# A change to a kernel

A Trainium2 kernel in raw Bass. Each change is traced through the code before it is run; then its result is given, and at the end why.

## The inputs

From the reference program:

~~~python
kernel_name = 'mk_lm_tower_d1_tok_ids1024_r4_bf1a18'
~~~

The reference program's inputs, by name, type and shape:

~~~text
x: int32 [4, 1024]
L0_tok_emb_table: float32 [50257, 256]
L0_attn_norm1_w: float32 [256]
L0_attn_norm1_b: float32 [256]
L0_attn_wq: float32 [256, 256]
L0_attn_bq: float32 [256]
L0_attn_wk: float32 [256, 256]
L0_attn_bk: float32 [256]
L0_attn_wv: float32 [256, 256]
L0_attn_bv: float32 [256]
L0_attn_wg: float32 [256, 256]
L0_attn_bg: float32 [256]
L0_attn_wo: float32 [256, 256]
L0_attn_bo: float32 [256]
L0_attn_gn_w: float32 [256]
L0_attn_gn_b: float32 [256]
L0_attn_norm2_w: float32 [256]
L0_attn_norm2_b: float32 [256]
L0_attn_w_in: float32 [256, 1364]
L0_attn_b_in: float32 [1364]
L0_attn_w_out: float32 [682, 256]
L0_attn_b_out: float32 [256]
L0_ffn_gate_w: float32 [256, 32]
L0_ffn_gate_b: float32 [32]
L0_ffn_w1: float32 [32, 256, 1024]
L0_ffn_b1: float32 [32, 1024]
L0_ffn_w2: float32 [32, 1024, 256]
L0_ffn_b2: float32 [32, 256]
~~~

## The kernel

This version passes the check below. Parts that the changes do not touch are left out, as marked.

~~~python
import concourse.bass as bass
from concourse import mybir
from contextlib import ExitStack
import numpy as np
f32 = mybir.dt.float32
bf16 = mybir.dt.bfloat16
i32 = mybir.dt.int32
u32 = mybir.dt.uint32
ALU = mybir.AluOpType
ACT = mybir.ActivationFunctionType
AX = mybir.AxisListType
P = 128
B, S, D = 4, 1024, 256
T = B * S
KD = D // P
H, HD = 16, 16
J = 4
GT = J * P
G = T // GT
HID = 682
NH = -(-HID // P)
HW = [min(P, HID - n * P) for n in range(NH)]
E, F, C = 32, 1024, 308
MF = F // P
SP_ = 104
SJ = 3
CP = SP_ * SJ
ROW = D + 2
EPS = 1e-5
DUMP = CP
V_N1W, V_N1B, V_BQ, V_BK, V_BG, V_GNW, V_GNB, V_N2W, V_N2B = range(0, 18, 2)
V_BU = 18
V_BGL = V_BU + NH
V_ALL = V_BGL + NH
K_PE = 0
K_Q = K_PE + 8 * D
K_K = K_Q + KD * P
K_BD = K_K + KD * P
K_CAUSAL = K_BD + KD * P
K_ID = K_CAUSAL + P
K_STRICT = K_ID + P
K_IOTA = K_STRICT + P
K_TOK = K_IOTA + E
K_PAR = K_TOK + 8
K_ALL = K_PAR + 2
# ... lines 46 to 58 left out
    same = (p[:, None] // HD == p[None, :] // HD)
# ... lines 60 to 70 left out
def build(nc, idx, emb, consts, empty, vecs, rows, wq, wk, wv, wg, wo, w_in, w_out, gate_w, gate_b, w1, b1, w2, b2,
          out, xe):
    ctx = ExitStack()
    with ctx:
        def sb(name, shape, dt=f32):
            return ctx.enter_context(nc.sbuf_tensor(name, shape, dt))
        def sem(name):
            return ctx.enter_context(nc.semaphore(name))
        const = sb("const", [P, K_ALL])
        vec = sb("vec", [P, V_ALL])
        row = sb("row", [P, 3, D])
        gb = sb("gb", [P, E])
        Wq, Wk, Wv, Wg, Wo = (sb(n, [P, KD, D]) for n in ("Wq", "Wk", "Wv", "Wg", "Wo"))
        Win = sb("Win", [P, KD, 2 * HID])
        Wout = sb("Wout", [P, NH, D])
        Gw = sb("Gw", [P, KD, E])
        strict = sb("strict", [P, P], bf16)
        ones = sb("ones", [P, P], bf16)
        half = sb("half", [P, 64])
        euler = sb("euler", [P, J])
        emptyrow = sb("emptyrow", [SP_, SJ * ROW])
        B1 = sb("B1", [P, E, MF])
        B2 = sb("B2", [P, E, KD])
        pe_tab = const[:, K_PE:K_Q].rearrange("p (c d) -> p c d", d=D)
        q_tab = const[:, K_Q:K_K].rearrange("p (m n) -> p m n", m=KD)
        k_tab = const[:, K_K:K_BD].rearrange("p (m n) -> p m n", m=KD)
        bd_tab = const[:, K_BD:K_CAUSAL]
        causal = const[:, K_CAUSAL:K_ID]
        ident = const[:, K_ID:K_STRICT]
# ... lines 100 to 107 left out
        qT = sb("qT", [P, KD, GT])
        kT = sb("kT", [P, KD, GT])
        kX = sb("kX", [P, 2, KD, GT])
        gateT = sb("gateT", [P, KD, GT])
        v = sb("v", [P, J, D])
        ktok = sb("ktok", [P, J, D])
        sm = sb("sm", [P, J, 4, P])
        state = sb("state", [P, KD * P])
# ... lines 116 to 123 left out
        prodT = sb("prodT", [P, NH, GT])
# ... lines 125 to 140 left out
        def tiny(n):
            off[0] += n
            return small[:, off[0] - n:off[0]]
        st_h, st_2, st_3 = (tiny(24).rearrange("p (j n) -> p j n", j=J) for _ in range(3))
        mv_h, mv_2, mv_3 = (tiny(8).rearrange("p (j n) -> p j n", j=J) for _ in range(3))
        ve_h, r1, va_h, r2, ve_2, r_2, ve_3, r_3, dl, ed, den, wt1 = (tiny(J) for _ in range(12))
        gsum, gvar, grst = (tiny(64) for _ in range(3))
        pos, slf, over = (tiny(J * 2) for _ in range(3))
        W1 = [sb(f"W1{n}", [P, KD, F]) for n in range(2)]
        W2 = [sb(f"W2{n}", [P, MF, D]) for n in range(2)]
        xr = [kX[0:SP_, n, :, :].rearrange("p k n -> p (k n)")[:, 0:SJ * ROW].rearrange("p (j n) -> p j n", j=SJ)
              for n in range(2)]
        xeT = [t[:, :, 0:CP] for t in (qT, kT)]
        heT = prodT[:, :, :].rearrange("p n t -> p (n t)")[:, 0:MF * CP].rearrange("p (m c) -> p m c", m=MF)
        yT = v[:, :, :].rearrange("p j d -> p (j d)")[:, 0:KD * CP].rearrange("p (k c) -> p k c", k=KD)
        yw = ktok[0:SP_, 0:SJ, :]
        bank = [ctx.enter_context(nc.psum_tensor(f"bank{n}", [P, 512], f32)) for n in range(8)]
        in_small, in_w, in_ffn, in_moe, in_empty = (sem(n) for n in ("in_small", "in_w", "in_ffn", "in_moe", "in_empty"))
        consts_set = sem("consts_set")
# ... lines 160 to 168 left out
        v_full, v_taken = sem("v_full"), sem("v_taken")
# ... lines 170 to 189 left out
        oacc_set, slot_set, wt_set = sem("oacc_set"), sem("slot_set"), sem("wt_set")
        scattered = sem("scattered")
        bn = sem("bn")
        w1_in = [sem(f"w1_in{n}") for n in range(2)]
        w2_in = [sem(f"w2_in{n}") for n in range(2)]
        xr_in = [sem(f"xr_in{n}") for n in range(2)]
        xeT_full, xeT_taken = sem("xeT_full"), sem("xeT_taken")
        h1_full, h1_taken = sem("h1_full"), sem("h1_taken")
        y_full, y_taken = sem("y_full"), sem("y_taken")
        yt_full, yt_taken = sem("yt_full"), sem("yt_taken")
        added = sem("added")
        block = ctx.enter_context(nc.Block())
        def wait(eng, s, n):
            if isinstance(n, int) and n <= 0:
                return
            eng.wait_ge(s, n)
        def wait_apart(eng, s, n):
            wait(eng, s, n)
            if not isinstance(n, int):
                eng.sem_inc(passed, 1)
        def steps(eng, step):
            step(0, 0, True, False, True, 0)
            with eng.Fori(0, (G - 2) // 2) as i:
                for r in range(2):
                    step(i * 2 + (1 + r), (1 + r) % 2, True, True, True, i + r)
            step(G - 1, 1, True, True, False, G // 2 - 1)
            step(G, 0, False, True, False, G // 2)
        def experts(eng, part):
            part(0, 0, True, False, 1)
            part(1, 1, False, False, 1)
            with eng.Fori(0, (E - 4) // 2) as i:
                for r in range(2):
                    part(i * 2 + (2 + r), r, False, False, i + 2)
            part(E - 2, 0, False, False, E // 2)
            part(E - 1, 1, False, True, E // 2)
        @block.sync
        def _(sp):
            sp.dma_start(const[:, :], consts).then_inc(in_small, 16)
            sp.dma_start(vec[:, :], vecs).then_inc(in_small, 16)
            sp.dma_start(row[:, :, :], rows.partition_broadcast(P)).then_inc(in_small, 16)
            sp.dma_start(gb[:, :], gate_b.partition_broadcast(P)).then_inc(in_small, 16)
            sp.dma_start(Gw[:, :, :], gate_w.rearrange("(k p) n -> p k n", p=P)).then_inc(in_small, 16)
            for dst, src in ((Wq, wq), (Wk, wk), (Wg, wg), (Wv, wv), (Wo, wo)):
                sp.dma_start(dst[:, :, :], src.rearrange("(k p) n -> p k n", p=P)).then_inc(in_w, 16)
            sp.dma_start(Win[:, :, :], w_in.rearrange("(k p) n -> p k n", p=P)).then_inc(in_ffn, 16)
            full = HID // P
            sp.dma_start(Wout[:, 0:full, :], w_out[0:full * P, :].rearrange("(k p) n -> p k n", p=P)).then_inc(in_ffn, 16)
            sp.dma_start(Wout[0:HID - full * P, full, :], w_out[full * P:HID, :]).then_inc(in_ffn, 16)
            sp.dma_start(emptyrow[:, :], empty.rearrange("p j n -> p (j n)")).then_inc(in_empty, 16)
            sp.wait_ge(in_empty, 16)
            sp.dma_start(xe.rearrange("(e p j) n -> p e (j n)", e=E, p=SP_),
                         emptyrow[:, :].unsqueeze(1).to_broadcast([SP_, E, SJ * ROW])).then_inc(slots_empty, 16)
            sp.dma_start(B1[:, :, :], b1).then_inc(in_moe, 16)
            sp.dma_start(B2[:, :, :], b2).then_inc(in_moe, 16)
            for n in range(2):
                sp.dma_start(W1[n][:, :, :], w1[n]).then_inc(w1_in[n], 16)
                sp.dma_start(W2[n][:, :, :], w2[n]).then_inc(w2_in[n], 16)
            out_g = out[0:T, :].rearrange("(g j p) d -> g p j d", j=J, p=P)
            def step(s, par, first, second, ahead, seq):
                if second:
                    wait(sp, hf_set, 2 * s)
                    sp.dma_start(out_g[s - 1], hf[:, :, :]).then_inc(out_done, 16)
            steps(sp, step)
            sp.dma_start(out[T:T + DUMP, :].rearrange("(p j) d -> p (j d)", p=SP_), emptyrow[:, 0:SJ * D]).then_inc(out_done, 16)
            sp.wait_ge(scattered, 16 * 2 * J * G)
            xe_e = xe.rearrange("(e p j) n -> e p j n", e=E, p=SP_)
            def part(e, b, first, last, n):
                if first:
                    for x in range(2):
                        sp.dma_start(xr[x], xe_e[x]).then_inc(xr_in[x], 16)
                    return
                if last:
                    return
                wait(sp, y_full, 2 * e)
                sp.dma_start(W1[1 - b][:, :, :], w1[e + 1]).then_inc(w1_in[1 - b], 16)
                sp.dma_start(W2[1 - b][:, :, :], w2[e + 1]).then_inc(w2_in[1 - b], 16)
                wait(sp, added, 16 * SJ * e)
                sp.dma_start(xr[1 - b], xe_e[e + 1]).then_inc(xr_in[1 - b], 16)
            experts(sp, part)
            sp.wait_ge(out_done, 16 * (G + 1))
        @block.gpsimd
        def _(pool):
            pool.memset(half[:, :], -0.5).then_inc(consts_set, 1)
            pool.memset(euler[:, :], float(np.e)).then_inc(consts_set, 1)
            pool.memset(ones[:, :], 1.0).then_inc(consts_set, 1)
            pool.memset(oacc[:, :], 0.0).then_inc(consts_set, 1)
            pool.wait_ge(consts_set, 4)
            pool.wait_ge(in_small, 16 * 5)
            def gather(g):
                wait_apart(pool, h_set, g)
                pool.dma_start(idxg[:, :], idx[g]).then_inc(idx_in, 16)
                wait_apart(pool, idx_in, 16 * (g + 1))
                for j in range(J):
                    pool.indirect_dma_start(emb_in[:, j, :], None, emb,
                                            bass.IndirectOffsetOnAxis(ap=idxg[:, j:j + 1], axis=0)).then_inc(emb_landed, 16)
            def head(g, par):
                wait_apart(pool, emb_landed, 16 * J * (g + 1))
                pool.tensor_tensor(hres[par][:, :, :], emb_in[:, :, :], pe_tab[:, J * par:J * par + J, :],
                                   ALU.add).then_inc(h_set, 1)
            def head_roots(g, par):
                wait_apart(pool, stats_h, g + 1)
# ... lines 291 to 301 left out
            def a_plus_bo(g, par):
                wait_apart(pool, an_set, g + 1)
                pool.tensor_tensor(a[par][:, :, :], a[par][:, :, :],
                                   row[:, 1, :].unsqueeze(1).to_broadcast([P, J, D]), ALU.add).then_inc(abo_set, 1)
# ... lines 306 to 309 left out
            def step(s, par, first, second, ahead, seq):
                p = s - 1
                if ahead:
                    gather(s + 1)
                if second:
                    wait_apart(pool, wo_taken, 2 * s)
                    wait_apart(pool, out_done, 16 * p)
                    wait_apart(pool, xt_set, p)
                    pool.tensor_tensor(hf[:, :, :], hres[1 - par][:, :, :], a[1 - par][:, :, :], ALU.add).then_inc(hx_add, 1)
                    wait_apart(pool, hx_add, s)
                    pool.tensor_tensor(hf[:, :, :], hf[:, :, :], row[:, 2, :].unsqueeze(1).to_broadcast([P, J, D]),
                                       ALU.add).then_inc(hx_set, 1)
                if ahead:
                    head(s + 1, 1 - par)
                    head_roots(s + 1, 1 - par)
                if first:
                    for n in range(2):
                        if n == 1 and ahead:
                            a_plus_bo(s + 1, 1 - par)
                        wait_apart(pool, gvar_set, 2 * s + n + 1)
                        gv = gvar[:, 32 * n:32 * n + 32]
                        pool.tensor_scalar(gv, gv, 1.0 / HD, EPS, ALU.mult, ALU.add).then_inc(gve_set, 1)
                        wait_apart(pool, gve_set, 2 * s + n + 1)
                        pool.tensor_tensor(grst[:, 32 * n:32 * n + 32], gv, half[:, 0:32], ALU.pow).then_inc(grst_set, 1)
                if second:
                    wait_apart(pool, stats_3, s)
                    pool.tensor_scalar(ve_3, mv_3[:, :, 1], EPS, None, ALU.add).then_inc(ve_3_set, 1)
                    wait_apart(pool, ve_3_set, s)
                    pool.tensor_tensor(r_3, ve_3, half[:, 0:J], ALU.pow).then_inc(r_3_set, 1)
                    wait_apart(pool, dl_set, s)
                    pool.tensor_tensor(ed, euler[:, :], dl, ALU.pow).then_inc(ed_set, 1)
                if first:
                    wait_apart(pool, stats_2, s + 1)
                    pool.tensor_scalar(ve_2, mv_2[:, :, 1], EPS, None, ALU.add).then_inc(ve_2_set, 1)
                    wait_apart(pool, ve_2_set, s + 1)
                    pool.tensor_tensor(r_2, ve_2, half[:, 0:J], ALU.pow).then_inc(r_2_set, 1)
                if second:
                    if isinstance(s, int) and s == 1:
                        pass
                    pool.wait_ge(slots_empty, 16)
                    wait_apart(pool, slot_set, s)
                    wait_apart(pool, wt_set, s)
                    for j in range(J):
                        for k in range(2):
                            pool.indirect_dma_start(
                                xe, bass.IndirectOffsetOnAxis(ap=slot[:, 2 * j + k:2 * j + k + 1], axis=0),
                                pl[:, j, k, :], None, bounds_check=E * CP - 1, oob_is_err=False).then_inc(scattered, 16)
            steps(pool, step)
            def part(e, b, first, last, n):
                if first:
                    pool.wait_ge(out_done, 16 * (G + 1))
                wait_apart(pool, added, 16 * SJ * e)
                for j in range(SJ):
                    if j == 0:
                        wait_apart(pool, yt_taken, 2 * (e + 1))
                    pool.indirect_dma_start(
                        out, bass.IndirectOffsetOnAxis(ap=xr[b][:, j, D:D + 1].bitcast(i32), axis=0),
                        yw[:, j, :], None, compute_op=ALU.add).then_inc(added, 16)
            experts(pool, part)
            pool.wait_ge(added, 16 * SJ * E)
        @block.scalar
        def _(act):
            act.wait_ge(in_small, 16 * 5)
            def vcol(n):
                return vec[:, n:n + 1]
            def normed(g, par):
                wait(act, a_set, g + 1)
                wait(act, r2_set, g + 1)
                for j in range(J):
                    last = act.activation(an[:, j, :], a[par][:, j, :], ACT.Copy, scale=r2[:, j:j + 1])
                last.then_inc(an_set, 1)
            def xT(g):
                for k in range(KD):
                    wait(act, xT_full, KD * g + k + 1)
                    act.activation(xnT[:, k, :], bank[6 + k][:, :], ACT.Identity,
                                   scale=vcol(V_N1W + k), bias=vcol(V_N1B + k)).then_inc(xT_taken, 1)
            normed(0, 0)
            xT(0)
            def step(s, par, first, second, ahead, seq):
                p = s - 1
                def u(j):
                    if not second:
                        return
                    wait(act, u_full, NH * p + j + 1)
                    wait(act, prod_set, NH * p + max(j - 1, 0))
                    w = HW[j]
                    act.activation(su[0:w, j % 2, :], bank[4][0:w, :], ACT.Silu,
                                   bias=vec[0:w, V_BU + j:V_BU + j + 1]).then_inc(u_taken, 1)
                def take_ret(c):
                    if not first:
                        return
                    wait(act, ret_full, J * s + c + 1)
                    if c == 0:
                        wait(act, gn_set, 2 * s)
                    act.activation(ret[:, c, :], bank[6][:, 0:D], ACT.Copy).then_inc(ret_taken, 1)
                def squares(n):
                    if not first:
                        return
                    wait(act, xc_set, 2 * s + n + 1)
                    wait(act, gvar_set, 2 * s + n)
                    act.activation(sq[:, :, :], ret[:, 2 * n:2 * n + 2, :], ACT.Square).then_inc(sq_set, 1)
# ... lines 411 to 442 left out
                if first:
                    for m in range(KD):
                        wait(act, gnT_full, KD * s + m + 1)
                        act.activation(gnT[:, m, :], bank[m][:, :], ACT.Identity,
                                       scale=vcol(V_GNW + m), bias=vcol(V_GNB + m)).then_inc(gnT_taken, 1)
                if second:
                    for k in range(KD):
                        wait(act, xtT_full, KD * p + k + 1)
                        act.activation(xtT[:, k, :], bank[4 + k][:, :], ACT.Copy).then_inc(xtT_taken, 1)
                if ahead:
                    xT(s + 1)
            steps(act, step)
            act.wait_ge(in_moe, 32)
            def part(e, b, first, last, n):
                def take_x(e, b):
                    for k in range(KD):
                        wait(act, xeT_full, KD * e + k + 1)
                        act.activation(xeT[b][:, k, :], bank[4 + k][:, 0:CP], ACT.Copy).then_inc(xeT_taken, 1)
                if first:
                    take_x(0, 0)
                for m in range(MF):
                    wait(act, h1_full, MF * e + m + 1)
                    if m == 0:
                        wait(act, y_full, KD * e)
                    act.activation(heT[:, m, :], bank[m % 2][:, 0:CP], ACT.Gelu,
                                   bias=B1_e(act, e, m)).then_inc(h1_taken, 1)
                if not last:
                    take_x(e + 1, 1 - b)
            def B1_e(act, e, m):
                return B1[:, :, :].rearrange("p e m -> p (e m)")[:, bass.ds(e * MF + m, 1)]
            experts(act, part)
        @block.vector
        def _(dve):
            dve.wait_ge(in_small, 16 * 5)
            dve.tensor_copy(strict[:, :], const[:, K_STRICT:K_IOTA]).then_inc(strict_set, 1)
            dve.tensor_copy(tokf[:, :], tok0).then_inc(strict_set, 1)
            dve.wait_ge(consts_set, 4)
            def stats(x, st, mv, done, n_bn):
                for j in range(J):
                    last = dve.bn_stats(st[:, j, :], x[:, j, :])
                last.then_inc(bn, 1)
                wait_apart(dve, bn, n_bn)
                for j in range(J):
                    last = dve.bn_aggr(mv[:, j, :], st[:, j, :])
                last.then_inc(done, 1)
            def bn_count(s, first, second, ahead, which):
                n = 1 + (3 * s - 1 if not (isinstance(s, int) and s == 0) else 0)
                if isinstance(s, int) and s == G:
                    n = 1 + 3 * s - 2
                order = [ahead, second, first]
                return n + sum(order[:which + 1])
            def head_stats(g, par, n_bn):
                wait(dve, h_set, g + 1)
                stats(hres[par], st_h, mv_h, stats_h, n_bn)
            def head_norm(g, par):
                wait(dve, r1_set, g + 1)
                wait(dve, hx_add, g - 1)
                for j in range(J):
                    last = dve.tensor_scalar(a[par][:, j, :], hres[par][:, j, :], mv_h[:, j, 0:1], r1[:, j:j + 1],
                                             ALU.subtract, ALU.mult)
                last.then_inc(a_set, 1)
            head_stats(0, 0, 1)
            head_norm(0, 0)
            def step(s, par, first, second, ahead, seq):
                p = s - 1
                def glu(j):
                    if not second:
                        return
                    w = HW[j]
                    wait(dve, g_full, NH * p + j + 1)
                    wait(dve, u_taken, NH * p + j + 1)
                    dve.scalar_tensor_tensor(prodT[0:w, j, :], bank[5][0:w, :], vec[0:w, V_BGL + j:V_BGL + j + 1],
                                             su[0:w, j % 2, :], ALU.add, ALU.mult).then_inc(prod_set, 1)
                def mask(c):
                    if not first:
                        return
                    for q in range(4):
                        wait(dve, sc_full, 16 * s + 4 * c + q + 1)
                        dve.tensor_tensor(sm[:, q, :, :], bank[q][:, :].rearrange("p (h n) -> p h n", h=4),
                                          causal.unsqueeze(1).to_broadcast([P, 4, P]), ALU.mult).then_inc(sc_masked, 1)
                def next_state(c):
                    if not first:
                        return
                    wait(dve, kv_full, J * s + c + 1)
                    if par == 0 and c == 0:
                        dve.tensor_tensor(state[:, :], bank[7][:, 0:D], bd_tab, ALU.mult).then_inc(state_set, 1)
                        return
                    dve.tensor_tensor(stmp[:, :], bank[7][:, 0:D], state[:, :], ALU.add).then_inc(kv_added, 1)
                    dve.wait_ge(kv_added, seq * 7 + (4 * par + c))
                    dve.tensor_tensor(state[:, :], stmp[:, :], bd_tab, ALU.mult).then_inc(state_set, 1)
                def gn_mean(n):
                    if not first:
                        return
                    r4 = ret[:, 2 * n:2 * n + 2, :].rearrange("p j (h d) -> p (j h) d", h=H)
                    gs = gsum[:, 32 * n:32 * n + 32]
                    wait(dve, ret_taken, J * s + 2 * n + 2)
                    dve.tensor_reduce(gs, r4, AX.X, ALU.add).then_inc(gsum_set, 1)
                    wait(dve, gsum_set, 2 * s + n + 1)
                    dve.scalar_tensor_tensor(r4, gs.unsqueeze(2).to_broadcast([P, 32, HD]), -1.0 / HD, r4,
                                             ALU.mult, ALU.add).then_inc(xc_set, 1)
                def gn_var(n):
                    if not first:
                        return
                    wait(dve, sq_set, 2 * s + n + 1)
                    if n == 0:
                        wait(dve, grst_set, 2 * s)
                    dve.tensor_reduce(gvar[:, 32 * n:32 * n + 32],
                                      sq[:, :, :].rearrange("p j (h d) -> p (j h) d", h=H), AX.X, ALU.add).then_inc(gvar_set, 1)
                if first:
                    for n in range(4):
                        w, m = n // 2, n % 2
                        wait(dve, qk_full, 4 * s + n + 1)
                        dve.scalar_tensor_tensor(
# ... lines 556 to 558 left out
                            (q_tab, k_tab)[w][:, m, :].unsqueeze(1).to_broadcast([P, J, P]),
                            ALU.add, ALU.mult).then_inc(qk_taken, 1)
                    for i in range(2):
                        wait(dve, v_full, 2 * s + i + 1)
                        dve.tensor_tensor(v[:, 2 * i:2 * i + 2, :], bank[i][:, :].rearrange("p (j d) -> p j d", j=2),
                                          row[:, 0, :].unsqueeze(1).to_broadcast([P, 2, D]), ALU.add).then_inc(v_taken, 1)
                glu(0)
                mask(0)
                glu(1)
# ... lines 568 to 612 left out
                def residual(i):
                    if not first:
                        return
                    wait(dve, abo_set, s + 1)
                    wait(dve, wo_full, 2 * s + i + 1)
                    dve.tensor_tensor(a[par][:, 2 * i:2 * i + 2, :], bank[2 + i][:, :].rearrange("p (j d) -> p j d", j=2),
                                      a[par][:, 2 * i:2 * i + 2, :], ALU.add).then_inc(wo_taken, 1)
# ... lines 620 to 646 left out
                if second:
# ... lines 648 to 666 left out
                    dve.scalar_tensor_tensor(slf, idf[:, :, :].rearrange("p j k -> p (j k)"), float(CP), pos,
                                             ALU.mult, ALU.add).then_inc(route, 1)
                    dve.tensor_scalar(over, pos, float(C), 1e6, ALU.is_ge, ALU.mult).then_inc(route, 1)
                    dve.wait_ge(route, 7 * p + 7)
                    dve.tensor_tensor(slot[:, :], slf, over, ALU.add).then_inc(slot_set, 1)
                if first:
                    wait(dve, r_2_set, s + 1)
# ... lines 674 to 676 left out
                    last.then_inc(x2n_set, 1)
            steps(dve, step)
            def part(e, b, first, last, n):
                def weighted(e, b):
                    wait(dve, added, 16 * SJ * e)
                    for n in range(2):
                        wait(dve, yt_full, 2 * e + n + 1)
                        for j in ((0, 1), (2,))[n]:
                            ins = dve.tensor_scalar(yw[:, j, :], bank[2 + n][0:SP_, (j % 2) * D:(j % 2 + 1) * D],
                                                    xr[b][:, j, D + 1:D + 2], None, ALU.mult)
                        ins.then_inc(yt_taken, 1)
                if not first:
                    weighted(e - 1, 1 - b)
                for k in range(KD):
                    wait(dve, y_full, KD * e + k + 1)
                    dve.tensor_scalar(yT[:, k, :], bank[6 + k][:, 0:CP],
                                      B2[:, :, :].rearrange("p e k -> p (e k)")[:, bass.ds(e * KD + k, 1)], None,
                                      ALU.add).then_inc(y_taken, 1)
                if last:
                    weighted(e, b)
            dve.wait_ge(in_moe, 32)
            experts(dve, part)
        @block.tensor
        def _(pe):
            pe.wait_ge(in_small, 16 * 5)
            pe.wait_ge(strict_set, 2)
            pe.wait_ge(consts_set, 4)
            def mm(o, l, r, start, stop, loose=False):
                return pe.matmul(o, l, r, start=start, stop=stop, skip_group_check=loose)
            def xT(g):
                wait(pe, an_set, g + 1)
                wait(pe, ret_taken, J * g)
                wait(pe, state_set, J * g)
                for k in range(KD):
                    for j in range(J):
                        last = pe.transpose(bank[6 + k][:, j * P:(j + 1) * P], an[:, j, k * P:(k + 1) * P], ident)
                    last.then_inc(xT_full, 1)
            xT(0)
            pe.wait_ge(in_w, 16 * 5)
            def step(s, par, first, second, ahead, seq):
                p = s - 1
                def glu(j):
                    if not second:
                        return
                    w = HW[j]
                    if j == 0:
                        wait(pe, x2T_taken, KD * s)
                        if first:
                            wait(pe, gate_taken, KD * (s + 1))
                        else:
                            wait(pe, lg_taken, p)
                            wait(pe, cnt_taken, p)
                    wait(pe, u_taken, NH * p + j)
                    for k in range(KD):
                        last = mm(bank[4][0:w, :], Win[:, k, j * P:j * P + w], x2T[:, k, :], k == 0, k == KD - 1)
                    last.then_inc(u_full, 1)
                    wait(pe, prod_set, NH * p + j)
                    for k in range(KD):
                        last = mm(bank[5][0:w, :], Win[:, k, HID + j * P:HID + j * P + w], x2T[:, k, :], k == 0, k == KD - 1)
                    last.then_inc(g_full, 1)
# ... lines 737 to 751 left out
                def chunk(c):
# ... lines 753 to 758 left out
                        for m in range(KD):
                            mm(bank[6][:, m * P:(m + 1) * P], qT[:, m, t], state[:, m * P:(m + 1) * P], m == 0, False, True)
                    for m in range(KD):
                        last = mm(bank[7][:, m * P:(m + 1) * P], ktok[:, c, m * P:(m + 1) * P], v[:, c, m * P:(m + 1) * P],
                                  True, True)
                    last.then_inc(kv_full, 1)
                    for q in range(4):
                        wait(pe, sc_masked, 16 * s + 4 * c + q + 1)
                        for n in range(4):
                            h = (n // 2) * 8 + 2 * q + n % 2
                            last = mm(bank[6][:, h * HD:(h + 1) * HD], sm[:, q, n, :], v[:, c, h * HD:(h + 1) * HD],
                                      empty_state and q == 0 and n == 0, q == 3 and n == 3, True)
                        if q == 3:
                            last.then_inc(ret_full, 1)
# ... lines 773 to 884 left out
            def chunk(c):
                chunk(c).then_inc(ret_full, 1)
            steps(pe, step)
            def part(e, b, first, last, n):
                def to_features(e, b, n):
                    wait(pe, xr_in[b], 16 * n)
                    wait(pe, xeT_taken, KD * e)
                    for k in range(KD):
                        for j in range(SJ):
                            ins = pe.transpose(bank[4 + k][:, j * SP_:(j + 1) * SP_], xr[b][:, j, k * P:(k + 1) * P],
                                               const[0:SP_, K_ID:K_ID + SP_])
                        ins.then_inc(xeT_full, 1)
                def to_tokens(e):
                    wait(pe, y_taken, KD * (e + 1))
                    wait(pe, yt_taken, 2 * e)
                    for n in range(2):
                        for j in ((0, 1), (2,))[n]:
                            for k in range(KD):
                                ins = pe.transpose(bank[2 + n][0:SP_, (j % 2) * D + k * P:(j % 2) * D + (k + 1) * P],
                                                   yT[:, k, j * SP_:(j + 1) * SP_], ident)
                        ins.then_inc(yt_full, 1)
                if first:
                    to_features(0, 0, 1)
                wait(pe, w1_in[b], 16 * n)
                wait(pe, xeT_taken, KD * (e + 1))
                for m in range(MF):
                    wait(pe, h1_taken, MF * e + m - 1)
                    for k in range(KD):
                        ins = mm(bank[m % 2][:, 0:CP], W1[b][:, k, m * P:(m + 1) * P], xeT[b][:, k, :], k == 0, k == KD - 1)
                    ins.then_inc(h1_full, 1)
                if not first:
                    to_tokens(e - 1)
                if not last:
                    to_features(e + 1, 1 - b, n if b == 0 else n + 1)
                wait(pe, w2_in[b], 16 * n)
                wait(pe, h1_taken, MF * (e + 1))
                for k in range(KD):
                    wait(pe, y_taken, KD * e)
                    for m in range(MF):
                        ins = mm(bank[6 + k][:, 0:CP], W2[b][:, m, k * P:(k + 1) * P], heT[:, m, :], m == 0, m == MF - 1)
                    ins.then_inc(y_full, 1)
                if last:
                    to_tokens(e)
            experts(pe, part)
def kernel(**x):
    import concourse.bacc as _bacc
    from concourse.bass_utils import run_bass_kernel_spmd as _run
    def get(name):
        return np.asarray(x[name])
    def columns(a, n):
        a = np.concatenate([a, np.zeros(n * P - a.shape[0], a.dtype)])
        return a.reshape(n, P).T
    A, M = "L0_attn_", "L0_ffn_"
# ... lines 938 to 956 left out
    args = [nc.dram_tensor(n, v.shape, mybir.dt.from_np(v.dtype), kind="ExternalInput").ap() for n, v in arrays.items()]
    out = nc.dram_tensor("out", [T + DUMP, D], f32, kind="ExternalOutput").ap()
    xe = nc.dram_tensor("xe", [E * CP, ROW], f32, kind="Internal").ap()
# ... lines 960 to 963 left out
~~~

## The check

Each version is built for the chip and then run in the instruction-level simulator with its race detector on. The run must end, and the outputs must be finite and agree with the reference within bounds. A version can fail by a data race, a semaphore race, a deadlock, NaN or inf, wrong values, a read of memory that it has not written, or a refusal by the build. The simulator fills memory that was never written with NaN and refuses most reads of bytes that still belong to an earlier tile.

## Change 1, to the kernel above

~~~diff
--- before.py
+++ after.py
@@ -3,6 +3,7 @@
 from contextlib import ExitStack
 import numpy as np
 f32 = mybir.dt.float32
+f32r = mybir.dt.float32r
 bf16 = mybir.dt.bfloat16
 i32 = mybir.dt.int32
 u32 = mybir.dt.uint32
@@ -72,14 +73,20 @@
           out, xe):
     ctx = ExitStack()
     with ctx:
+        place = [ctx]
         def sb(name, shape, dt=f32):
-            return ctx.enter_context(nc.sbuf_tensor(name, shape, dt))
+            return place[-1].enter_context(nc.sbuf_tensor(name, shape, dt))
         def sem(name):
             return ctx.enter_context(nc.semaphore(name))
         const = sb("const", [P, K_ALL])
         vec = sb("vec", [P, V_ALL])
         row = sb("row", [P, 3, D])
         gb = sb("gb", [P, E])
+        B1 = sb("B1", [P, E, MF])
+        B2 = sb("B2", [P, E, KD])
+        W1 = sb("W1", [P, KD, F])
+        W2 = sb("W2", [P, MF, D])
+        place.append(ExitStack())
         Wq, Wk, Wv, Wg, Wo = (sb(n, [P, KD, D]) for n in ("Wq", "Wk", "Wv", "Wg", "Wo"))
         Win = sb("Win", [P, KD, 2 * HID])
         Wout = sb("Wout", [P, NH, D])
@@ -89,8 +96,6 @@
         half = sb("half", [P, 64])
         euler = sb("euler", [P, J])
         emptyrow = sb("emptyrow", [SP_, SJ * ROW])
-        B1 = sb("B1", [P, E, MF])
-        B2 = sb("B2", [P, E, KD])
         pe_tab = const[:, K_PE:K_Q].rearrange("p (c d) -> p c d", d=D)
         q_tab = const[:, K_Q:K_K].rearrange("p (m n) -> p m n", m=KD)
         k_tab = const[:, K_K:K_BD].rearrange("p (m n) -> p m n", m=KD)
@@ -109,7 +114,7 @@
         kT = sb("kT", [P, KD, GT])
         kX = sb("kX", [P, 2, KD, GT])
         gateT = sb("gateT", [P, KD, GT])
-        v = sb("v", [P, J, D])
+        vz = sb("vz", [P, J, H * 4 * HD])
         ktok = sb("ktok", [P, J, D])
         sm = sb("sm", [P, J, 4, P])
         state = sb("state", [P, KD * P])
@@ -146,14 +151,17 @@
         ve_h, r1, va_h, r2, ve_2, r_2, ve_3, r_3, dl, ed, den, wt1 = (tiny(J) for _ in range(12))
         gsum, gvar, grst = (tiny(64) for _ in range(3))
         pos, slf, over = (tiny(J * 2) for _ in range(3))
-        W1 = [sb(f"W1{n}", [P, KD, F]) for n in range(2)]
-        W2 = [sb(f"W2{n}", [P, MF, D]) for n in range(2)]
-        xr = [kX[0:SP_, n, :, :].rearrange("p k n -> p (k n)")[:, 0:SJ * ROW].rearrange("p (j n) -> p j n", j=SJ)
-              for n in range(2)]
-        xeT = [t[:, :, 0:CP] for t in (qT, kT)]
-        heT = prodT[:, :, :].rearrange("p n t -> p (n t)")[:, 0:MF * CP].rearrange("p (m c) -> p m c", m=MF)
-        yT = v[:, :, :].rearrange("p j d -> p (j d)")[:, 0:KD * CP].rearrange("p (k c) -> p k c", k=KD)
-        yw = ktok[0:SP_, 0:SJ, :]
+        place.pop().close()
+        place.append(ctx.enter_context(ExitStack()))
+        W1h, W1l = (sb(n, [P, KD, F], f32r) for n in ("W1h", "W1l"))
+        W2h, W2l = (sb(n, [P, MF, D], f32r) for n in ("W2h", "W2l"))
+        xr = [sb(f"xr{n}", [SP_, SJ, ROW]) for n in range(2)]
+        meta = [sb(f"meta{n}", [SP_, SJ, 2]) for n in range(2)]
+        xeh, xel = (sb(n, [P, KD, CP], f32r) for n in ("xeh", "xel"))
+        he = sb("he", [P, 2, CP])
+        heh, hel = (sb(n, [P, MF, CP], f32r) for n in ("heh", "hel"))
+        yT = sb("yT", [P, KD, CP])
+        yw = sb("yw", [SP_, SJ, D])
         bank = [ctx.enter_context(nc.psum_tensor(f"bank{n}", [P, 512], f32)) for n in range(8)]
         in_small, in_w, in_ffn, in_moe, in_empty = (sem(n) for n in ("in_small", "in_w", "in_ffn", "in_moe", "in_empty"))
         consts_set = sem("consts_set")
@@ -190,10 +198,13 @@
         oacc_set, slot_set, wt_set = sem("oacc_set"), sem("slot_set"), sem("wt_set")
         scattered = sem("scattered")
         bn = sem("bn")
-        w1_in = [sem(f"w1_in{n}") for n in range(2)]
-        w2_in = [sem(f"w2_in{n}") for n in range(2)]
+        w1_in, w2_in = sem("w1_in"), sem("w2_in")
+        w1h_set, w1l_set = sem("w1h_set"), sem("w1l_set")
+        w2h_set, w2l_set = sem("w2h_set"), sem("w2l_set")
+        meta_set = sem("meta_set")
+        heh_set, hel_set = sem("heh_set"), sem("hel_set")
         xr_in = [sem(f"xr_in{n}") for n in range(2)]
-        xeT_full, xeT_taken = sem("xeT_full"), sem("xeT_taken")
+        xeT_full, xeh_set, xel_set = sem("xeT_full"), sem("xeh_set"), sem("xel_set")
         h1_full, h1_taken = sem("h1_full"), sem("h1_taken")
         y_full, y_taken = sem("y_full"), sem("y_taken")
         yt_full, yt_taken = sem("yt_full"), sem("yt_taken")
@@ -207,6 +218,9 @@
             wait(eng, s, n)
             if not isinstance(n, int):
                 eng.sem_inc(passed, 1)
+        def own_columns(j, g, n):
+            whole = vz[:, j, g * 256:g * 256 + 16]
+            return bass.AP(whole.tensor, whole.offset, [list(whole.ap[0]), [256, n], [4 * HD + HD, 4], [1, HD]])
         def steps(eng, step):
             step(0, 0, True, False, True, 0)
             with eng.Fori(0, (G - 2) // 2) as i:
@@ -241,9 +255,8 @@
                          emptyrow[:, :].unsqueeze(1).to_broadcast([SP_, E, SJ * ROW])).then_inc(slots_empty, 16)
             sp.dma_start(B1[:, :, :], b1).then_inc(in_moe, 16)
             sp.dma_start(B2[:, :, :], b2).then_inc(in_moe, 16)
-            for n in range(2):
-                sp.dma_start(W1[n][:, :, :], w1[n]).then_inc(w1_in[n], 16)
-                sp.dma_start(W2[n][:, :, :], w2[n]).then_inc(w2_in[n], 16)
+            sp.dma_start(W1[:, :, :], w1[0]).then_inc(w1_in, 16)
+            sp.dma_start(W2[:, :, :], w2[0]).then_inc(w2_in, 16)
             out_g = out[0:T, :].rearrange("(g j p) d -> g p j d", j=J, p=P)
             def step(s, par, first, second, ahead, seq):
                 if second:
@@ -255,16 +268,17 @@
             xe_e = xe.rearrange("(e p j) n -> e p j n", e=E, p=SP_)
             def part(e, b, first, last, n):
                 if first:
-                    for x in range(2):
-                        sp.dma_start(xr[x], xe_e[x]).then_inc(xr_in[x], 16)
-                    return
+                    sp.dma_start(xr[0][:, :, :], xe_e[0]).then_inc(xr_in[0], 16)
                 if last:
                     return
-                wait(sp, y_full, 2 * e)
-                sp.dma_start(W1[1 - b][:, :, :], w1[e + 1]).then_inc(w1_in[1 - b], 16)
-                sp.dma_start(W2[1 - b][:, :, :], w2[e + 1]).then_inc(w2_in[1 - b], 16)
-                wait(sp, added, 16 * SJ * e)
-                sp.dma_start(xr[1 - b], xe_e[e + 1]).then_inc(xr_in[1 - b], 16)
+                if not first:
+                    wait(sp, xeT_full, KD * e)
+                    wait(sp, meta_set, e)
+                sp.dma_start(xr[1 - b][:, :, :], xe_e[e + 1]).then_inc(xr_in[1 - b], 16)
+                wait(sp, w1l_set, KD * (e + 1))
+                sp.dma_start(W1[:, :, :], w1[e + 1]).then_inc(w1_in, 16)
+                wait(sp, w2l_set, KD * (e + 1))
+                sp.dma_start(W2[:, :, :], w2[e + 1]).then_inc(w2_in, 16)
             experts(sp, part)
             sp.wait_ge(out_done, 16 * (G + 1))
         @block.gpsimd
@@ -273,7 +287,8 @@
             pool.memset(euler[:, :], float(np.e)).then_inc(consts_set, 1)
             pool.memset(ones[:, :], 1.0).then_inc(consts_set, 1)
             pool.memset(oacc[:, :], 0.0).then_inc(consts_set, 1)
-            pool.wait_ge(consts_set, 4)
+            pool.memset(vz[:, :, :], 0.0).then_inc(consts_set, 1)
+            pool.wait_ge(consts_set, 5)
             pool.wait_ge(in_small, 16 * 5)
             def gather(g):
                 wait_apart(pool, h_set, g)
@@ -358,12 +373,14 @@
             def part(e, b, first, last, n):
                 if first:
                     pool.wait_ge(out_done, 16 * (G + 1))
+                wait_apart(pool, xr_in[b], 16 * n)
                 wait_apart(pool, added, 16 * SJ * e)
+                pool.tensor_copy(meta[b][:, :, :], xr[b][:, :, D:ROW]).then_inc(meta_set, 1)
+                wait_apart(pool, meta_set, e + 1)
+                wait_apart(pool, yt_taken, SJ * (e + 1))
                 for j in range(SJ):
-                    if j == 0:
-                        wait_apart(pool, yt_taken, 2 * (e + 1))
                     pool.indirect_dma_start(
-                        out, bass.IndirectOffsetOnAxis(ap=xr[b][:, j, D:D + 1].bitcast(i32), axis=0),
+                        out, bass.IndirectOffsetOnAxis(ap=meta[b][:, j, 0:1].bitcast(i32), axis=0),
                         yw[:, j, :], None, compute_op=ALU.add).then_inc(added, 16)
             experts(pool, part)
             pool.wait_ge(added, 16 * SJ * E)
@@ -454,21 +471,45 @@
             steps(act, step)
             act.wait_ge(in_moe, 32)
             def part(e, b, first, last, n):
-                def take_x(e, b):
+                def xe_high(e):
                     for k in range(KD):
                         wait(act, xeT_full, KD * e + k + 1)
-                        act.activation(xeT[b][:, k, :], bank[4 + k][:, 0:CP], ACT.Copy).then_inc(xeT_taken, 1)
-                if first:
-                    take_x(0, 0)
+                        act.activation(xeh[:, k, :], bank[4 + k][:, 0:CP], ACT.Copy).then_inc(xeh_set, 1)
+                def w1_high(e):
+                    wait(act, w1_in, 16 * (e + 1))
+                    wait(act, h1_full, MF * e)
+                    for k in range(KD):
+                        act.activation(W1h[:, k, :], W1[:, k, :], ACT.Copy).then_inc(w1h_set, 1)
+                def w2_high(e, k):
+                    if k == 0:
+                        wait(act, w2_in, 16 * (e + 1))
+                        wait(act, y_full, KD * e)
+                    act.activation(W2h[:, 4 * k:4 * k + 4, :], W2[:, 4 * k:4 * k + 4, :], ACT.Copy).then_inc(w2h_set, 1)
+                def weighted(e, b):
+                    wait(act, added, 16 * SJ * e)
+                    wait(act, meta_set, e + 1)
+                    for j in range(SJ):
+                        wait(act, yt_full, SJ * e + max(j + 1, 2))
+                        act.activation(yw[:, j, :], bank[4 + j // 2][0:SP_, (j % 2) * D:(j % 2 + 1) * D], ACT.Copy,
+                                       scale=meta[b][:, j, 1:2]).then_inc(yt_taken, 1)
+                if first:
+                    xe_high(0)
+                    w1_high(0)
                 for m in range(MF):
                     wait(act, h1_full, MF * e + m + 1)
-                    if m == 0:
-                        wait(act, y_full, KD * e)
-                    act.activation(heT[:, m, :], bank[m % 2][:, 0:CP], ACT.Gelu,
-                                   bias=B1_e(act, e, m)).then_inc(h1_taken, 1)
+                    wait(act, hel_set, MF * e + m - 1 if m > 1 or not first else 0)
+                    act.activation(he[:, m % 2, :], bank[m % 4][:, 0:CP], ACT.Gelu,
+                                   bias=B1_col(e, m)).then_inc(h1_taken, 1)
+                    if m == 1 or m == 3:
+                        w2_high(e, m // 2)
+                    if m == 5 and not first:
+                        weighted(e - 1, 1 - b)
                 if not last:
-                    take_x(e + 1, 1 - b)
-            def B1_e(act, e, m):
+                    xe_high(e + 1)
+                    w1_high(e + 1)
+                else:
+                    weighted(e, b)
+            def B1_col(e, m):
                 return B1[:, :, :].rearrange("p e m -> p (e m)")[:, bass.ds(e * MF + m, 1)]
             experts(act, part)
         @block.vector
@@ -476,7 +517,7 @@
             dve.wait_ge(in_small, 16 * 5)
             dve.tensor_copy(strict[:, :], const[:, K_STRICT:K_IOTA]).then_inc(strict_set, 1)
             dve.tensor_copy(tokf[:, :], tok0).then_inc(strict_set, 1)
-            dve.wait_ge(consts_set, 4)
+            dve.wait_ge(consts_set, 5)
             def stats(x, st, mv, done, n_bn):
                 for j in range(J):
                     last = dve.bn_stats(st[:, j, :], x[:, j, :])
@@ -560,8 +601,11 @@
                             ALU.add, ALU.mult).then_inc(qk_taken, 1)
                     for i in range(2):
                         wait(dve, v_full, 2 * s + i + 1)
-                        dve.tensor_tensor(v[:, 2 * i:2 * i + 2, :], bank[i][:, :].rearrange("p (j d) -> p j d", j=2),
-                                          row[:, 0, :].unsqueeze(1).to_broadcast([P, 2, D]), ALU.add).then_inc(v_taken, 1)
+                        for jj in range(2):
+                            last = dve.tensor_tensor(own_columns(2 * i + jj, 0, 4),
+                                                     bank[i][:, jj * D:(jj + 1) * D].rearrange("p (g r d) -> p g r d", g=4, r=4),
+                                                     row[:, 0, :].rearrange("p (g r d) -> p g r d", g=4, r=4), ALU.add)
+                        last.then_inc(v_taken, 1)
                 glu(0)
                 mask(0)
                 glu(1)
@@ -677,30 +721,47 @@
                     last.then_inc(x2n_set, 1)
             steps(dve, step)
             def part(e, b, first, last, n):
-                def weighted(e, b):
-                    wait(dve, added, 16 * SJ * e)
-                    for n in range(2):
-                        wait(dve, yt_full, 2 * e + n + 1)
-                        for j in ((0, 1), (2,))[n]:
-                            ins = dve.tensor_scalar(yw[:, j, :], bank[2 + n][0:SP_, (j % 2) * D:(j % 2 + 1) * D],
-                                                    xr[b][:, j, D + 1:D + 2], None, ALU.mult)
-                        ins.then_inc(yt_taken, 1)
-                if not first:
-                    weighted(e - 1, 1 - b)
+                def xe_low(e):
+                    for k in range(KD):
+                        wait(dve, xeh_set, KD * e + k + 1)
+                        dve.tensor_tensor(xel[:, k, :], bank[4 + k][:, 0:CP], xeh[:, k, :].bitcast(f32),
+                                          ALU.subtract).then_inc(xel_set, 1)
+                def w1_low(e):
+                    for k in range(KD):
+                        wait(dve, w1h_set, KD * e + k + 1)
+                        dve.tensor_tensor(W1l[:, k, :], W1[:, k, :], W1h[:, k, :].bitcast(f32),
+                                          ALU.subtract).then_inc(w1l_set, 1)
+                def w2_low(e, k):
+                    wait(dve, w2h_set, KD * e + k + 1)
+                    t = slice(4 * k, 4 * k + 4)
+                    dve.tensor_tensor(W2l[:, t, :], W2[:, t, :], W2h[:, t, :].bitcast(f32), ALU.subtract).then_inc(w2l_set, 1)
+                if first:
+                    xe_low(0)
+                    w1_low(0)
+                for m in range(MF):
+                    wait(dve, h1_taken, MF * e + m + 1)
+                    dve.tensor_copy(heh[:, m, :], he[:, m % 2, :]).then_inc(heh_set, 1)
+                    wait(dve, heh_set, MF * e + m + 1)
+                    dve.tensor_tensor(hel[:, m, :], he[:, m % 2, :], heh[:, m, :].bitcast(f32), ALU.subtract).then_inc(hel_set, 1)
+                    if m == 2 or m == 4:
+                        w2_low(e, m // 2 - 1)
+                if not last:
+                    xe_low(e + 1)
+                    w1_low(e + 1)
                 for k in range(KD):
                     wait(dve, y_full, KD * e + k + 1)
+                    if k == 0:
+                        wait(dve, yt_full, SJ * e)
                     dve.tensor_scalar(yT[:, k, :], bank[6 + k][:, 0:CP],
                                       B2[:, :, :].rearrange("p e k -> p (e k)")[:, bass.ds(e * KD + k, 1)], None,
                                       ALU.add).then_inc(y_taken, 1)
-                if last:
-                    weighted(e, b)
             dve.wait_ge(in_moe, 32)
             experts(dve, part)
         @block.tensor
         def _(pe):
             pe.wait_ge(in_small, 16 * 5)
             pe.wait_ge(strict_set, 2)
-            pe.wait_ge(consts_set, 4)
+            pe.wait_ge(consts_set, 5)
             def mm(o, l, r, start, stop, loose=False):
                 return pe.matmul(o, l, r, start=start, stop=stop, skip_group_check=loose)
             def xT(g):
@@ -759,14 +820,14 @@
                         for m in range(KD):
                             mm(bank[6][:, m * P:(m + 1) * P], qT[:, m, t], state[:, m * P:(m + 1) * P], m == 0, False, True)
                     for m in range(KD):
-                        last = mm(bank[7][:, m * P:(m + 1) * P], ktok[:, c, m * P:(m + 1) * P], v[:, c, m * P:(m + 1) * P],
+                        last = mm(bank[7][:, m * P:(m + 1) * P], ktok[:, c, m * P:(m + 1) * P], own_columns(c, 2 * m, 2),
                                   True, True)
                     last.then_inc(kv_full, 1)
                     for q in range(4):
                         wait(pe, sc_masked, 16 * s + 4 * c + q + 1)
                         for n in range(4):
                             h = (n // 2) * 8 + 2 * q + n % 2
-                            last = mm(bank[6][:, h * HD:(h + 1) * HD], sm[:, q, n, :], v[:, c, h * HD:(h + 1) * HD],
+                            last = mm(bank[6][:, h // 4 * 64:h // 4 * 64 + 64], sm[:, q, n, :], vz[:, c, h * 64:h * 64 + 64],
                                       empty_state and q == 0 and n == 0, q == 3 and n == 3, True)
                         if q == 3:
                             last.then_inc(ret_full, 1)
@@ -888,7 +949,7 @@
             def part(e, b, first, last, n):
                 def to_features(e, b, n):
                     wait(pe, xr_in[b], 16 * n)
-                    wait(pe, xeT_taken, KD * e)
+                    wait(pe, yt_taken, SJ * (e - 1) if not first or e else 0)
                     for k in range(KD):
                         for j in range(SJ):
                             ins = pe.transpose(bank[4 + k][:, j * SP_:(j + 1) * SP_], xr[b][:, j, k * P:(k + 1) * P],
@@ -896,33 +957,41 @@
                         ins.then_inc(xeT_full, 1)
                 def to_tokens(e):
                     wait(pe, y_taken, KD * (e + 1))
-                    wait(pe, yt_taken, 2 * e)
-                    for n in range(2):
-                        for j in ((0, 1), (2,))[n]:
-                            for k in range(KD):
-                                ins = pe.transpose(bank[2 + n][0:SP_, (j % 2) * D + k * P:(j % 2) * D + (k + 1) * P],
-                                                   yT[:, k, j * SP_:(j + 1) * SP_], ident)
+                    wait(pe, xel_set, KD * (e + 2) if not last or not same(e) else KD * E)
+                    for j in range(SJ):
+                        for k in range(KD):
+                            ins = pe.transpose(bank[4 + j // 2][0:SP_, (j % 2) * D + k * P:(j % 2) * D + (k + 1) * P],
+                                               yT[:, k, j * SP_:(j + 1) * SP_], ident)
                         ins.then_inc(yt_full, 1)
+                def same(x):
+                    return isinstance(x, int) and x == E - 1
+                def product(o, high, low, n, steps):
+                    for k in range(steps):
+                        n(k)
+                        (ah, bh), (al, bl) = high(k), low(k)
+                        for t, (x, y) in enumerate(((ah, bh), (ah, bl), (al, bh))):
+                            ins = mm(o, x, y, k == 0 and t == 0, k == steps - 1 and t == 2)
+                    return ins
                 if first:
                     to_features(0, 0, 1)
-                wait(pe, w1_in[b], 16 * n)
-                wait(pe, xeT_taken, KD * (e + 1))
+                wait(pe, w1l_set, KD * (e + 1))
+                wait(pe, xel_set, KD * (e + 1))
                 for m in range(MF):
-                    wait(pe, h1_taken, MF * e + m - 1)
-                    for k in range(KD):
-                        ins = mm(bank[m % 2][:, 0:CP], W1[b][:, k, m * P:(m + 1) * P], xeT[b][:, k, :], k == 0, k == KD - 1)
-                    ins.then_inc(h1_full, 1)
-                if not first:
-                    to_tokens(e - 1)
+                    wait(pe, h1_taken, MF * e + m - 3 if m > 3 or not first else 0)
+                    t = slice(m * P, (m + 1) * P)
+                    product(bank[m % 4][:, 0:CP], lambda k: (W1h[:, k, t], xeh[:, k, :]),
+                            lambda k: (W1l[:, k, t], xel[:, k, :]), lambda k: None, KD).then_inc(h1_full, 1)
+                    if m == 3 and not first:
+                        to_tokens(e - 1)
                 if not last:
                     to_features(e + 1, 1 - b, n if b == 0 else n + 1)
-                wait(pe, w2_in[b], 16 * n)
-                wait(pe, h1_taken, MF * (e + 1))
+                wait(pe, w2l_set, KD * (e + 1))
                 for k in range(KD):
+                    t = slice(k * P, (k + 1) * P)
                     wait(pe, y_taken, KD * e)
-                    for m in range(MF):
-                        ins = mm(bank[6 + k][:, 0:CP], W2[b][:, m, k * P:(k + 1) * P], heT[:, m, :], m == 0, m == MF - 1)
-                    ins.then_inc(y_full, 1)
+                    product(bank[6 + k][:, 0:CP], lambda m: (W2h[:, m, t], heh[:, m, :]),
+                            lambda m: (W2l[:, m, t], hel[:, m, :]),
+                            lambda m: wait(pe, hel_set, MF * e + m + 1) if k == 0 else None, MF).then_inc(y_full, 1)
                 if last:
                     to_tokens(e)
             experts(pe, part)
~~~

### Trace

1. Hunks in order.
 - `place` stack: `sb` enters the top stack. `B1`, `B2`, single `W1`, `W2` move to the outer one; `Wq` through the `tiny` slices sit in an inner stack that is closed.
 - `v` becomes `vz` [P, 4, 1024].
 - After the close: `W1h/W1l/W2h/W2l`, `xr`, `meta`, `xeh/xel`, `he`, `heh/hel`, `yT`, `yw`.
 - Semaphores: `w1_in`, `w2_in` single; new `w1h_set`, `w1l_set`, `w2h_set`, `w2l_set`, `meta_set`, `heh_set`, `hel_set`, `xeh_set`, `xel_set`.
 - `own_columns` access pattern; SP loads and expert `part` rewritten; memset of `vz`, `consts_set` 5.
 - Pool copies `meta`; ACT rounds high halves and weights; DVE computes low halves; v add writes `vz`.
 - PE: chunk uses `vz`; expert products have three terms, h1 on banks 0-3, features and tokens on banks 4-5, y on banks 6-7.

2. `vz` layout. `own_columns(j, g, n)` has steps 256, 80, 1. Head h = 4g+r lands at 256g+80r = 64h+16r. The slice `vz[:, c, h*64:h*64+64]` puts it at columns 16(h%4) of the block `h // 4 * 64`, so output columns are 16h. For the state product, `own_columns(c, 2 * m, 2)` gives heads 8m to 8m+7, 128 columns. The gaps are zero by the memset, and PE and DVE both wait `consts_set` 5. Layout agrees.

3. PSUM accumulation with 64-wide outputs. With an empty state, q=0 n=0 starts and clears the bank's bits; h=1 adds to block 0, h=8 overwrites block 2. With a state, the two 128-wide products wrote all columns. Per the Trainium skill's PSUM page, a clear bit overwrites and a set bit adds, so sums are right.

4. Space. `const` is 12968 B, the expert tensors are 4×8192 + 6192 + 48 + 4992 + 2496 + 19968 + 2496 + 3072 = 72032 B, and `W1`+`W2` 16384 B. The expert phase is far from the limit, and the first phase shed 16 KiB of weights for 12 KiB of `vz`, while `B1`/`B2` remain.

5. SP and weights. e=0: `xr[1]` loads, then `w1l_set` 2, `W1` ← w1[1], `w2l_set` 2. `W1` is read by ACT (`w1h_set`) and then DVE (`w1l_set`), so both readers are finished. e=1: `xeT_full` 2 and `meta_set` 1 free `xr[0]`. e=16: `xeT_full` 32 covers features of 15, `meta_set` 16 covers its copy. e=31 returns. One DMA at a time uses `w1_in`, since the next follows ACT's wait on it. Counts 16(e+1) are exact.

6. `meta` and `yw`. Pool at e waits `added` 48e, so scatters of e-1 are done and `meta[b]` from e-2 is free; ACT's read of it is covered by `yt_taken` 3(e-1), waited in part e-2. ACT writes `yw` after `added` 48e. Those close.

7. PSUM banks in the experts. h1: m=4, e=0 waits `h1_taken` 1, bank 0; m=0, e=1 waits 5, which is m=4 of expert 0. Features of e+1 wait `yt_taken` 3e. Tokens of e-1 wait `xel_set` 2(e+1), so DVE has read the features of e; for the last call the count is 64 = KD·E. `weighted` waits for two `yt_full` before bank 4 and three before bank 5. No two engines share a bank.

8. Buffer reuse. `he[m%2]` waits `hel_set` 8e+m-1, the m-2 use. `heh/hel` are rewritten after DVE's own `y_full` 2e wait in the previous part. `W2h` waits `y_full` 2e, `W1h` waits `h1_full` 8e. `xeh` is rewritten after `xeT_full`, posted by PE transposes behind all h1 matmuls, which complete in order. `yT` waits `yt_full` 3e.

9. Deadlock. PE part e needs `w1l_set`/`xel_set` of e, set in DVE part e-1 before its y wait; `to_features(e+1)` is issued before y. ACT m=5 `weighted(e-1)` needs tokens issued by PE after m=3 and `meta_set` e, from Pool part e-1, which needs `added` 48(e-1). That needs `weighted(e-2)` in part e-1. The chain descends; part 31 finishes through `weighted(31)`.

10. Aliasing. Does every first-phase access end before the new owner writes? Offsets from the base after `W2`: five weights 0-10240, `Win` 10240-21152, `Wout` (6×1024) to 27296, `Gw` to 27552, `strict`, `ones`, `half` to 28320, `euler` to about 28336, `emptyrow` to about 31432 (small padding aside). Given lowest-free placement: `W1h` 0-8192, `W1l` to 16384, `W2h` to 24576, `W2l` 24576-32768. `emptyrow` lies wholly under `W2l`.

11. PE's readers of the weights precede `xeT_full`, which ACT and DVE follow, so `W1h`, `W1l`, `W2h` are ordered. For `emptyrow`, the last reader is `sp.dma_start(out[T:T + DUMP, :]..., emptyrow[:, 0:SJ * D]).then_inc(out_done, 16)`. SP then waits `scattered`, not `out_done`, and issues `xr[0]`.

12. Who waits for that read? Only Pool, `pool.wait_ge(out_done, 16 * (G + 1))` in its first part, and SP at its end. DVE's first write is `w2_low(0, 0)` after m=2: its waits are `xeh_set`, `w1h_set`, `h1_taken` 3, `heh_set`, `w2h_set` 1. ACT behind them waits `xeT_full`, `w1_in`, `h1_full`, `hel_set`, `w2_in` and, at e=0, no `meta_set`, because `weighted` is skipped when first. PE waits `xr_in[0]`, `w1l_set`, `xel_set`. None comes from Pool's expert part or `out_done`.

13. Does the later `xr[0]` load on SP's queue order it? The Trainium skill's DMA page says completion is not FIFO per issuing engine. It also says that within one engine's queue a later completion implies earlier reads finished; both copies span 104 partitions, so both would use 13 engines, which makes a physical clash unlikely. No semaphore carries that order, however, and the detector's treatment of queue order is not printed. `W2l[:, 0:4]` covers 24576-28672, touching `emptyrow` from about 28336; `w2_low(0, 1)` covers the rest.

14. The last `hf` store is likewise without a wait before the expert writes, but its allocation is in left-out lines, so it stays undecided. `xr0` at 32768 falls on left-out names too.

15. Forecast: arithmetic, counts and banks hold. What remains is the DVE write of `W2l` at expert 0 over the bytes of `emptyrow` that the `out[T:...]` DMA reads, with no semaphore path between them on any schedule. The race detector is expected to report it, unless it credits same-queue DMA order.

Verdict before the run: it fails with a data race (chance of passing: 36 in 100).

### Result

The version passed the check.

## Why change 1 passed

A near version failed with a data race:

~~~text
PsumBankConflict: PSUM bank conflict (core 0): Activation READ(bank4) and the earlier PE WRITE(bank4) both use PSUM bank 4, partitions 0-31, and nothing orders them: the earlier instruction is PE instruction #5702 and engine Activation is only synchronized with PE instructions through #5700.
Prior Instruction I-5390 :  PE Matmult out=[dt.float32@bank4_set+384:[[512, 104], [1, 128]]] in=[dt.float32@const_set+2944:[[3242, 128], [1, 128]], dt.float32@yT_set+416:[[624, 128], [1, 104]]] start_tensor_calc=True stop_tensor_calc=True is_transpose=True tile_size=(128, 128) tile_position=(0, 0)  update:S[yt_full]++1
[cut]
~~~

From that version to this one:

~~~diff
--- before.py
+++ after.py
@@ -490,5 +490,5 @@
                     wait(act, meta_set, e + 1)
                     for j in range(SJ):
-                        wait(act, yt_full, SJ * e + j + 1)
+                        wait(act, yt_full, SJ * e + max(j + 1, 2))
                         act.activation(yw[:, j, :], bank[4 + j // 2][0:SP_, (j % 2) * D:(j % 2 + 1) * D], ACT.Copy,
                                        scale=meta[b][:, j, 1:2]).then_inc(yt_taken, 1)
~~~

The place most easily broken is the handover of banks 4 and 5 from PE to ACT in the expert phase. `to_tokens` transposes into `bank[4 + j // 2]`, so j=0 and j=1 both write bank 4 and j=2 writes bank 5. `yt_full` rises once per j. The near version waited `SJ * e + j + 1`, so at j=0 ACT read bank 4 after one increment while PE could still write j=1.

Its message names that write: `bank4_set+384` is (j % 2)·256 + 128 for j=1, k=1, and `yT_set+416` is 312 + 104. ACT was synchronized only through #5700 and needed #5702; #5700 is likely the last transpose of j=0. Disjoint columns do not help: the Trainium skill's PSUM page and the message both count bank and quadrant.

Here `max(j + 1, 2)` gives 3e+2, 3e+2, 3e+3, so bank 4 is read after both of its writers and bank 5 after its own. The other side is closed too. `to_tokens(e - 1)` waits `xel_set` 2(e+1), reached only after ACT and DVE have read the features of e. `to_features(e + 1)` waits `yt_taken` 3e.

The trace in hindsight. Step 7 closed the real risk correctly, though its last sentence should say that users of a bank take turns. Steps 13 and 15 went wrong. They made the absence of a semaphore from the `emptyrow` read decisive, expecting the detector to give no credit to the order that a later completion on the same queue carries.

The code gives a chain. PE waits `xr_in[b]` before `to_features(0, 0, 1)`, ACT waits `xeT_full`, and DVE reaches `w2_low(0, 0)` only after `h1_taken` 3. So `W2l` is written after the `xr[0]` load has completed. The DMA page states that on one engine's queue a later completion means earlier reads are finished. Both copies have 104 partitions, hence k=13 and the lowest 13 engines. That rule guards exactly this read, and step 13 recited it, then set it aside. The pass fits a detector that credits it, likely; no message confirms that, nor the placement assumed in step 10.

The page's "not FIFO" warning concerns copies using different engines. The last `hf` store, with 128 partitions, is such a case; its placement is not printed, so its chip safety stays open, not run.

To carry over. When an on-chip bank holds several pieces that are signalled one by one, check that the first reader waits for the last writer of that bank. When SBUF bytes are reused after a DMA read, check whether a later waited DMA on the same queue and the same engines already implies that the read is finished.
